# Double-buffering of the per-bin source block and a new interleave of the turn, convert, multiply, finish and store steps with the message sums

A Trainium2 kernel in raw Bass, reviewed for correctness before it was run.

## The reference

~~~python
import numpy as np
import jax
import jax.numpy as jnp
def _softmax(x, axis=-1):
    return jax.nn.softmax(x, axis=axis)
def _gelu(x):
    return jax.nn.gelu(x, approximate=True)
def _silu(x):
    return jax.nn.silu(x)
def _sigmoid(x):
    return jax.nn.sigmoid(x)
def _layernorm(x, axis=-1, eps=1e-05):
    m = jnp.mean(x, axis=axis, keepdims=True)
    v = jnp.var(x, axis=axis, keepdims=True)
    return (x - m) / jnp.sqrt(v + eps)
def _scatter_add(tgt, idx, src, axis=0):
    return tgt.at[idx].add(src)
def _segment_sum(src, seg, n):
    return jax.ops.segment_sum(src, seg, n)
kernel_name = 'mk_rec_standalone_d1_rec_r8_ecd686'
def setup_inputs(seed: int=0):
    np.random.seed(seed)
    _w = jnp.asarray
    def _rec_inputs():
        import jax
        import jax.numpy as jnp
        _rk = jax.random.key(seed)
        r_x = jax.random.randint(jax.random.fold_in(_rk, 1), (2500,), 0, 2500, jnp.int32)
        return r_x
    r_x = _rec_inputs()
    def _L0_rec_setup():
        import jax, jax.numpy as jnp
        import numpy as np
        N_NODES = 2500
        N_EDGES = 40000
        D_EMB = 1024
        N_HID = 1024
        N_CLASS = 40
        def _spmm(row, col, val, x):
            msg = val[:, None] * x[col]
            return jax.ops.segment_sum(msg, row, num_segments=N_NODES)
        def _ngcf_layer(row, col, val, x, W1, W2):
            support = _spmm(row, col, val, x)
            return support @ W1 + support * x @ W2
        key = jax.random.key(seed)
        ks = jax.random.split(key, 10)
        x = jnp.arange(N_NODES, dtype=jnp.int64)
        edge_row = jax.random.randint(ks[0], (N_EDGES,), 0, N_NODES, dtype=jnp.int32)
        edge_col = jax.random.randint(ks[1], (N_EDGES,), 0, N_NODES, dtype=jnp.int32)
        edge_val = jax.random.uniform(ks[2], (N_EDGES,), dtype=jnp.float32)
        emb = jax.random.normal(ks[3], (N_NODES, D_EMB), dtype=jnp.float32) * 0.02
        s1 = 1.0 / np.sqrt(D_EMB)
        s2 = 1.0 / np.sqrt(N_HID)
        W1a = jax.random.normal(ks[4], (D_EMB, N_HID), dtype=jnp.float32) * s1
        W2a = jax.random.normal(ks[5], (D_EMB, N_HID), dtype=jnp.float32) * s1
        W1h = jax.random.normal(ks[6], (D_EMB, N_HID), dtype=jnp.float32) * s1
        W2h = jax.random.normal(ks[7], (D_EMB, N_HID), dtype=jnp.float32) * s1
        W1o = jax.random.normal(ks[8], (N_HID, N_CLASS), dtype=jnp.float32) * s2
        W2o = jax.random.normal(ks[9], (N_HID, N_CLASS), dtype=jnp.float32) * s2
        return {'x': x, 'edge_row': edge_row, 'edge_col': edge_col, 'edge_val': edge_val, 'emb': emb, 'W1a': W1a, 'W2a': W2a, 'W1h': W1h, 'W2h': W2h, 'W1o': W1o, 'W2o': W2o}
    _L0_rec_all = _L0_rec_setup()
    _L0_rec_in = {k: v for k, v in _L0_rec_all.items() if k in ('edge_row', 'edge_col', 'edge_val', 'emb', 'W1a', 'W2a', 'W1h', 'W2h', 'W1o', 'W2o')}
    del _L0_rec_all
    return {'r_x': r_x, 'L0_rec_edge_row': _L0_rec_in['edge_row'], 'L0_rec_edge_col': _L0_rec_in['edge_col'], 'L0_rec_edge_val': _L0_rec_in['edge_val'], 'L0_rec_emb': _L0_rec_in['emb'], 'L0_rec_W1a': _L0_rec_in['W1a'], 'L0_rec_W2a': _L0_rec_in['W2a'], 'L0_rec_W1h': _L0_rec_in['W1h'], 'L0_rec_W2h': _L0_rec_in['W2h'], 'L0_rec_W1o': _L0_rec_in['W1o'], 'L0_rec_W2o': _L0_rec_in['W2o']}
def reference(r_x, L0_rec_edge_row, L0_rec_edge_col, L0_rec_edge_val, L0_rec_emb, L0_rec_W1a, L0_rec_W2a, L0_rec_W1h, L0_rec_W2h, L0_rec_W1o, L0_rec_W2o):
    import jax
    import jax.numpy as jnp
    def _L0_rec_ref(x, edge_row, edge_col, edge_val, emb, W1a, W2a, W1h, W2h, W1o, W2o):
        import jax, jax.numpy as jnp
        import numpy as np
        N_NODES = 2500
        N_EDGES = 40000
        D_EMB = 1024
        N_HID = 1024
        N_CLASS = 40
        def _spmm(row, col, val, x):
            msg = val[:, None] * x[col]
            return jax.ops.segment_sum(msg, row, num_segments=N_NODES)
        def _ngcf_layer(row, col, val, x, W1, W2):
            support = _spmm(row, col, val, x)
            return support @ W1 + support * x @ W2
        h1 = jax.nn.relu(_ngcf_layer(edge_row, edge_col, edge_val, emb, W1a, W2a))
        h2 = jax.nn.relu(_ngcf_layer(edge_row, edge_col, edge_val, emb, W1h, W2h))
        out = _ngcf_layer(edge_row, edge_col, edge_val, h2, W1o, W2o)
        return jax.nn.log_softmax(out, axis=1)
    y = _L0_rec_ref(r_x, L0_rec_edge_row, L0_rec_edge_col, L0_rec_edge_val, L0_rec_emb, L0_rec_W1a, L0_rec_W2a, L0_rec_W1h, L0_rec_W2h, L0_rec_W1o, L0_rec_W2o)
    return y
_drawn_inputs = setup_inputs
def setup_inputs(seed=0):
    import zlib
    import numpy as np
    out = dict(_drawn_inputs(seed))
    spreads = {}
    factors = {'L0_rec_edge_val': 4.305,
     'L0_rec_emb': 3.361,
     'L0_rec_W1h': 3.345,
     'L0_rec_W2h': 8.0,
     'L0_rec_W2o': 8.0}
    for name, (base, spread) in spreads.items():
        noise = np.random.default_rng([zlib.crc32(name.encode()), seed]).standard_normal(out[name].shape)
        drawn = base * np.exp(spread * noise) if base else spread * noise
        out[name] = jnp.asarray(drawn.astype(out[name].dtype))
    for name, factor in factors.items():
        out[name] = (out[name] * factor).astype(out[name].dtype)
    return out
~~~

## The kernel before

This version passed the check below.

~~~python
from contextlib import ExitStack
import concourse.bass as bass
from concourse import mybir
DT = mybir.dt
F32, F32R, I32, BF16, F16 = DT.float32, DT.float32r, DT.int32, DT.bfloat16, DT.float16
ALU = mybir.AluOpType
ACT = mybir.ActivationFunctionType
AXIS = mybir.AxisListType
P = 128
N_NODES, N_EDGES, D, N_CLASS = 2500, 40000, 1024, 40
M = 125
BINS = N_NODES // M
EP = 125
EJ = N_EDGES // EP
TILE = 128
PAIR = 2 * TILE
PAIRS = (N_EDGES + BINS * (PAIR - 1)) // PAIR
RAW = 8
W_RAW = 4
MSG = (4, 8)
ROUND = RAW // 2
PAIRS = -(-PAIRS // ROUND) * ROUND
TILES = 2 * PAIRS
KC = D // P
HALF = 512
N_FIELDS = 5
GROUP = 8
COL_MID = N_NODES // 2
UNITS = (KC, KC // 2)
TURN = ({0: [0, 1], 1: [2], 2: [3], 3: [4], 4: [5], 5: [6], 6: [7]}, {0: [0, 1], 3: [2], 4: [3]})
CONVERT = ({0: [0, 1], 2: [2], 3: [3], 4: [4], 5: [5], 6: [6], 7: [7]}, {2: [0], 3: [1], 6: [2], 7: [3]})
MULTIPLY = ({1: [0], 2: [1], 3: [2], 4: [3], 5: [4], 6: [5], 7: [6]}, {4: [0], 5: [1], 7: [2]})
STARTS, EXTRAS = 0, 32
MAX_PAIR = PAIRS - 1
def ngcf_kernel(nc, edge_row, edge_col, edge_val, emb, w1h, w2h, w1o, w2o, out):
    h2 = nc.dram_tensor("h2", (N_NODES, D), F32, kind="Internal").ap()
    sources = [emb, h2]
    source_blocks = [t.rearrange("(b p) d -> b p d", p=M) for t in sources]
    h2_blocks = source_blocks[1]
    with ExitStack() as ctx:
        def sb(name, shape, dt):
            return ctx.enter_context(nc.sbuf_tensor(name, shape, dt))
        def sem(name):
            return ctx.enter_context(nc.semaphore(name))
        slot_val = sb("slot_val", [P, TILES], F32)
        slot_row = sb("slot_row", [P, TILES], F32)
        slot_col = sb("slot_col", [P, TILES + RAW], I32)
        gather_idx = sb("gather_idx", [P, RAW], I32)
        iota_row = sb("iota_row", [P, P], F32)
        row_hot = sb("row_hot", [P, 2, P], F32R)
        ident = sb("ident", [P, P], F32)
        table = sb("table", [P, 64], I32)
        stat = sb("stat", [P, 2, BINS], F32)
        def layer_sb(memory, layer):
            def named(name, shape, dt):
                return memory.enter_context(nc.sbuf_tensor(f"{name}{layer}", shape, dt))
            with nc.sbuf_tensor(f"raw{layer}", [P, RAW, D], F32) as raw:
                pass
            return (raw, named("msg_lo", [P, RAW, D], F32R),
                    named("msg_hi", [P, MSG[layer], D], F32R),
                    named("support", [P, D], F32),
                    named("block", [P, D], F32))
        hidden = ExitStack()
        w_hi = hidden.enter_context(nc.sbuf_tensor("w_hi", [P, 2 * KC, D], F32R))
        w_lo = hidden.enter_context(nc.sbuf_tensor("w_lo", [P, 2 * KC, D], F32R))
        with ExitStack() as binning:
            def bin_sb(name, shape, dt):
                return binning.enter_context(nc.sbuf_tensor(name, shape, dt))
            w_raw = bin_sb("w_raw", [P, W_RAW, D], F32)
            edge = bin_sb("edge", [P, 8, EJ], F32)
            edge_16 = bin_sb("edge_16", [P, N_FIELDS + 1, EJ], F16)
            hot_hi = bin_sb("hot_hi", [P, 2, GROUP, TILES], F16)
            hot_place = bin_sb("hot_place", [P, P, GROUP], F16)
            hot_lo = bin_sb("hot_lo", [P, 2, N_FIELDS, P, GROUP], F16)
            iota_place = bin_sb("iota_place", [P, P, GROUP], F16)
            iota_hi = bin_sb("iota_hi", [P, TILES], F16)
            lower = bin_sb("lower", [P, P], F32)
            ones = bin_sb("ones", [P, P], F32)
            bin_stat = bin_sb("bin_stat", [P, 6, BINS], F32)
            bin_int = bin_sb("bin_int", [P, BINS], I32)
        e_row_i, e_col_i = edge[0:EP, 0].bitcast(I32), edge[0:EP, 1].bitcast(I32)
        e_pos_i, e_tmp_i = e_row_i, e_col_i
        e_val, e_rowf, e_bin, e_ind, e_scan, e_tmp = (edge[0:EP, n] for n in range(2, 8))
        e_rank, e_hi = e_rowf, e_ind
        fields_bf, fields_f16 = edge_16[0:EP, 0:3].bitcast(BF16), edge_16[0:EP, 3:5]
        e_rloc, e_colc, e_lo = (edge_16[0:EP, n] for n in range(3, 6))
        with hidden:
            memory_0 = layer_sb(hidden, 0)
            h_sb = hidden.enter_context(nc.sbuf_tensor("h_sb", [P, D], F32))
            conv_hi = hidden.enter_context(nc.sbuf_tensor("conv_hi", [P, 2, 2, P], F32R))
            conv_lo = hidden.enter_context(nc.sbuf_tensor("conv_lo", [P, 2, 2, P], F32R))
        memory_1 = layer_sb(ctx, 1)
        conv_f32 = sb("conv_f32", [P, 2, 4, P], F32)
        w_out = sb("w_out", [P, 2, KC, N_CLASS], F32)
        logits_sb = sb("logits", [P, BINS, N_CLASS], F32)
        exps_sb = sb("exps", [P, BINS, N_CLASS], F32)
        raws, msgs_lo, msgs_hi, supports, blocks = zip(memory_0, memory_1)
        h_out, logits, exps = h_sb[0:M], logits_sb[0:M], exps_sb[0:M]
        ps = ctx.enter_context(nc.psum_tensor("ps", [P, 8, HALF], F32))
        BASE_BANK, FIELD_BANK = 0, 1
        SUM_BANK, OUT_BANK, T_BANK = (0, 2), 4, 6
        edges_in, consts_ready, counts_ready, base_ready = (
            sem("edges_in"), sem("consts_ready"), sem("counts_ready"), sem("base_ready"))
        place_ready, hot_ready, hot_used, slots_ready = (
            sem("place_ready"), sem("hot_ready"), sem("hot_used"), sem("slots_ready"))
        w_in = [sem(f"w_in{s}") for s in range(W_RAW)]
        w_hi_ready, w_lo_ready, w_out_in = sem("w_hi_ready"), sem("w_lo_ready"), sem("w_out_in")
        dve_step = sem("dve_step")
        LAYERS = (0, 1)
        def both(name):
            return [sem(f"{name}{layer}") for layer in LAYERS]
        row_in = [[sem(f"row_in{layer}_{s}") for s in range(RAW)] for layer in LAYERS]
        idx_copied, gathered = both("idx_copied"), both("gathered")
        gathers_begun, copies_begun = both("gathers_begun"), both("copies_begun")
        msg_hi_ready, msg_lo_ready, row_hot_ready = both("msg_hi_ready"), both("msg_lo_ready"), both("row_hot_ready")
        slot_free = both("slot_free")
        block_in, support_ready, product_ready = both("block_in"), both("support_ready"), both("product_ready")
        turned, conv_hi_ready, conv_lo_ready = both("turned"), both("conv_hi_ready"), sem("conv_lo_ready")
        unit_done, out_ready = both("unit_done"), both("out_ready")
        h2_stored = sem("h2_stored")
        soft_step, exp_ready, ln_ready, result_ready, stored = (
            sem("soft_step"), sem("exp_ready"), sem("ln_ready"), sem("result_ready"), sem("stored"))
        def bin_bounds(eng, b):
            first = eng.value_load(table[0:1, bass.ds(STARTS + b, 1)], min_val=0, max_val=MAX_PAIR)
            extra = eng.value_load(table[0:1, bass.ds(EXTRAS + b, 1)], min_val=0, max_val=MAX_PAIR)
            return first, extra
        def total_pairs(eng):
            return eng.value_load(table[0:1, STARTS + BINS:STARTS + BINS + 1], min_val=2 * ROUND, max_val=PAIRS)
        def portion(eng, first, extra, c, pair):
            lo = eng.snap(first + 1 + ((extra * c + KC - 1) >> 3))
            hi = eng.snap(first + 1 + ((extra * (c + 1) + KC - 1) >> 3))
            with eng.If(lo < hi):
                with eng.Fori(lo, hi) as i:
                    pair(i.with_bounds(min_val=1, max_val=MAX_PAIR))
        def unit_chunks(layer, u):
            size = KC // UNITS[layer]
            return range(u * size, (u + 1) * size)
        def turned_unit(layer, u):
            n = 2 * KC // UNITS[layer]
            return ps[:, T_BANK + u % 2, 0:n * P].rearrange("p (s m) -> p s m", s=n)[:, :, 0:M]
        block_ctx = ctx.enter_context(nc.Block())
        @block_ctx.sync
        def _(sp):
            sp.dma_start(e_row_i, edge_row.rearrange("(p j) -> p j", p=EP)).then_inc(edges_in, 16)
            sp.dma_start(e_col_i, edge_col.rearrange("(p j) -> p j", p=EP)).then_inc(edges_in, 16)
            sp.dma_start(e_val, edge_val.rearrange("(p j) -> p j", p=EP)).then_inc(edges_in, 16)
            for q in range(2 * KC):
                if q >= W_RAW:
                    sp.wait_ge(w_lo_ready, q - W_RAW + 1)
                w = (w1h, w2h)[q // KC]
                c = q % KC
                sp.dma_start(w_raw[:, q % W_RAW, :], w[c * P:(c + 1) * P, :]).then_inc(w_in[q % W_RAW], 16)
            sp.wait_ge(slots_ready, 1)
            total = total_pairs(sp)
            for layer in LAYERS:
                if layer == 1:
                    sp.wait_ge(h2_stored, 16 * BINS)
                    for k, w in enumerate((w1o, w2o)):
                        sp.dma_start(w_out[:, k], w.rearrange("(c p) k -> p c k", p=P)).then_inc(w_out_in, 16)
                with sp.Fori(0, total, RAW // 2) as i:
                    for s in range(RAW):
                        sp.wait_ge(row_in[layer][s], i * (32 // RAW) + 16)
                        sp.sem_inc(gathered[layer], 1)
            sp.wait_ge(result_ready, 1)
            sp.dma_start(out.rearrange("(b p) k -> p b k", p=M), logits).then_inc(stored, 16)
            sp.wait_ge(stored, 16)
        @block_ctx.gpsimd
        def _(pool):
            nc.gpsimd.iota(iota_row[:], pattern=[[1, P]], base=0, channel_multiplier=0,
                           allow_small_or_imprecise_dtypes=True).then_inc(consts_ready, 1)
            nc.gpsimd.iota(iota_place[:], pattern=[[1, P], [0, GROUP]], base=0, channel_multiplier=0,
                           allow_small_or_imprecise_dtypes=True).then_inc(consts_ready, 1)
            nc.gpsimd.iota(iota_hi[:], pattern=[[1, TILES]], base=0, channel_multiplier=0,
                           allow_small_or_imprecise_dtypes=True).then_inc(consts_ready, 1)
            nc.gpsimd.memset(ones[:], 1.0).then_inc(consts_ready, 1)
            pool.wait_ge(consts_ready, 4)
            nc.gpsimd.affine_select(out=lower[:], in_=ones[:], compare_op=ALU.is_gt, fill=0.0, base=0,
                                    pattern=[[1, P]], channel_multiplier=-1).then_inc(consts_ready, 1)
            nc.gpsimd.affine_select(out=ident[:], in_=ones[:], compare_op=ALU.is_equal, fill=0.0, base=0,
                                    pattern=[[1, P]], channel_multiplier=-1).then_inc(consts_ready, 1)
            for q in range(2 * KC):
                pool.wait_ge(w_hi_ready, q + 1)
                nc.gpsimd.tensor_tensor(w_lo[:, q, :], w_raw[:, q % W_RAW, :], w_hi[:, q, :].bitcast(F32),
                                        ALU.subtract).then_inc(w_lo_ready, 1)
            pool.wait_ge(w_lo_ready, 2 * KC)
            pool.wait_ge(slots_ready, 1)
            total = total_pairs(pool)
            for layer in LAYERS:
                if layer == 1:
                    pool.wait_ge(idx_copied[0], total + 1)
                    pool.sem_inc(copies_begun[layer], 1)
                    pool.wait_ge(h2_stored, 16 * BINS)
                source = sources[layer]
                ahead = RAW // 2
                def copy_idx(i, h):
                    nc.gpsimd.tensor_copy(gather_idx[:, 2 * h:2 * h + 2],
                                          slot_col[:, bass.ds(i * 2, 2)]).then_inc(idx_copied[layer], 1)
                def gather_pair(i, h):
                    pool.wait_ge(idx_copied[layer], i + 1)
                    for s in range(2):
                        if not isinstance(i, int):
                            pool.wait_ge(slot_free[layer], i * 2 + s + 1 + MSG[layer] - RAW)
                        pool.sem_inc(gathers_begun[layer], 1)
                        nc.gpsimd.indirect_dma_start(
                            out=raws[layer][:, 2 * h + s, :], out_offset=None, in_=source,
                            in_offset=bass.IndirectOffsetOnAxis(ap=gather_idx[:, 2 * h + s:2 * h + s + 1], axis=0),
                        ).then_inc(row_in[layer][2 * h + s], 16)
                    if not isinstance(i, int) or i >= ahead - 1:
                        pool.wait_ge(gathered[layer], (i + 1 - ahead) * 2 + 2)
                        pool.sem_inc(copies_begun[layer], 1)
                        copy_idx(i + 1, (h + 1) % ahead)
                for h in range(ahead):
                    copy_idx(h, h)
                for h in range(ahead):
                    gather_pair(h, h)
                with pool.Fori(ahead, total, ahead) as i:
                    i = i.with_bounds(min_val=ahead, max_val=PAIRS - ahead)
                    for h in range(ahead):
                        gather_pair(i + h, h)
        @block_ctx.scalar
        def _(act):
            nc.scalar.preload_act_table_set("natural_log_exp_and_others")
            for q in range(2 * KC):
                act.wait_ge(w_in[q % W_RAW], 16 * (q // W_RAW + 1))
                nc.scalar.activation(w_hi[:, q, :], w_raw[:, q % W_RAW, :], ACT.Copy).then_inc(w_hi_ready, 1)
            act.wait_ge(slots_ready, 1)
            for layer in LAYERS:
                raw, msg_hi, support, block = raws[layer], msgs_hi[layer], supports[layer][0:M], blocks[layer][0:M]
                def load_block(w):
                    act.dma_start(block, source_blocks[layer][bass.ds(w, 1)].rearrange("o p d -> (o p) d")
                                  ).then_inc(block_in[layer], 16)
                def pair(i):
                    slot = act.snap((i & (MSG[layer] // 2 - 1)) * 2)
                    raw_slot = act.snap((i & (RAW // 2 - 1)) * 2)
                    for s in range(2):
                        act.wait_ge(gathered[layer], i * 2 + s + 1)
                        act.wait_ge(slot_free[layer], i * 2 + s + 1)
                        nc.scalar.activation(msg_hi[:, bass.ds(slot + s, 1), :].rearrange("p o d -> p (o d)"),
                                             raw[:, bass.ds(raw_slot + s, 1), :].rearrange("p o d -> p (o d)"),
                                             ACT.Copy, scale=slot_val[:, bass.ds(i * 2 + s, 1)],
                                             ).then_inc(msg_hi_ready[layer], 1)
                def convert(w, u):
                    q = w * UNITS[layer] + u
                    act.wait_ge(turned[layer], q + 1)
                    if not isinstance(q, int) or q >= 2:
                        act.wait_ge(unit_done[layer], q - 1)
                    nc.scalar.activation((conv_hi, conv_f32)[layer][:, u % 2, :, 0:M], turned_unit(layer, u),
                                         ACT.Copy).then_inc(conv_hi_ready[layer], 1)
                def finish(w):
                    act.wait_ge(unit_done[layer], (w + 1) * UNITS[layer])
                    if layer == 0:
                        if not isinstance(w, int) or w >= 1:
                            act.wait_ge(h2_stored, w * 16)
                        nc.scalar.activation(h_out, ps[0:M, OUT_BANK:OUT_BANK + 2, :].rearrange("p n d -> p (n d)"),
                                             ACT.Relu).then_inc(out_ready[layer], 1)
                    else:
                        nc.scalar.activation(logits[:, bass.ds(w, 1), :].rearrange("p o k -> p (o k)"),
                                             ps[0:M, OUT_BANK, 0:N_CLASS], ACT.Copy).then_inc(out_ready[layer], 1)
                def store(w):
                    if layer == 0:
                        act.wait_ge(out_ready[layer], w + 1)
                        act.dma_start(h2_blocks[bass.ds(w, 1)].rearrange("o p d -> (o p) d"), h_out
                                      ).then_inc(h2_stored, 16)
                def leave(b, parity, end, later):
                    act.wait_ge(slot_free[layer], end * 2 + MSG[layer])
                    if later:
                        act.wait_ge(turned[layer], (b - 1) * UNITS[layer])
                    nc.scalar.activation(
                        support, ps[0:M, SUM_BANK[1 - parity]:SUM_BANK[1 - parity] + 2, :].rearrange("p n d -> p (n d)"),
                        ACT.Copy).then_inc(support_ready[layer], 1)
                def step(b, parity, sums=True, multiplies=True):
                    w = b - 1
                    later = not isinstance(b, int) or b >= 2
                    if sums:
                        first, extra = bin_bounds(act, b)
                        pair(first)
                    end = first if sums else total_pairs(act)
                    if multiplies:
                        leave(b, parity, end, later)
                    for c in range(KC):
                        if sums:
                            portion(act, first, extra, c, pair)
                        if multiplies:
                            for u in CONVERT[layer].get(c, []):
                                convert(w, u)
                            if c == 0 and later:
                                finish(w - 1)
                            if c == 1 and later:
                                store(w - 1)
                    if multiplies and sums:
                        load_block(b)
                if layer == 1:
                    act.wait_ge(h2_stored, 16 * BINS)
                load_block(0)
                step(0, 0, multiplies=False)
                step(1, 1)
                with act.Fori(2, BINS, 2) as b:
                    b = b.with_bounds(min_val=2, max_val=BINS - 2)
                    step(b, 0)
                    step(b + 1, 1)
                step(BINS, 0, sums=False)
                finish(BINS - 1)
                store(BINS - 1)
            act.wait_ge(soft_step, 2)
            nc.scalar.activation(exps, logits, ACT.Exp).then_inc(exp_ready, 1)
            act.wait_ge(soft_step, 3)
            nc.scalar.activation(stat[0:M, 1, :], stat[0:M, 0, :], ACT.Ln).then_inc(ln_ready, 1)
        @block_ctx.vector
        def _(dve):
            steps = [0]
            def then(ins):
                steps[0] += 1
                ins.then_inc(dve_step, 1)
                dve.wait_ge(dve_step, steps[0])
            for layer in LAYERS:
                dve.sem_inc(slot_free[layer], MSG[layer])
            dve.wait_ge(edges_in, 48)
            for k in range(3):
                then(nc.vector.tensor_copy(fields_bf[:, k], e_val))
                if k < 2:
                    then(nc.vector.tensor_tensor(e_val, e_val, fields_bf[:, k], ALU.subtract))
            nc.vector.tensor_scalar(e_colc, e_col_i, -float(COL_MID), None, ALU.add)
            then(nc.vector.tensor_copy(e_rowf, e_row_i))
            then(nc.vector.tensor_scalar(e_bin, e_rowf, float(M), None, ALU.is_ge))
            for b in range(2, BINS):
                then(nc.vector.scalar_tensor_tensor(out=e_bin, in0=e_rowf, scalar=float(M * b), in1=e_bin,
                                                    op0=ALU.is_ge, op1=ALU.add))
            then(nc.vector.scalar_tensor_tensor(out=e_rloc, in0=e_bin, scalar=-float(M), in1=e_rowf,
                                                op0=ALU.mult, op1=ALU.add))
            then(nc.vector.memset(e_rank, 0.0))
            count = bin_stat[0:EP, 0, :]
            dve.wait_ge(consts_ready, 6)
            ones_row = ones[0:EP, 0:1].broadcast_to([EP, EJ])
            for b in range(BINS):
                then(nc.vector.tensor_scalar(e_ind, e_bin, float(b), None, ALU.is_equal))
                then(nc.vector.tensor_tensor_scan(e_scan, ones_row, e_ind, 0.0, ALU.mult, ALU.add))
                nc.vector.tensor_copy(count[:, b:b + 1], e_scan[:, EJ - 1:EJ])
                then(nc.vector.tensor_tensor(e_tmp, e_ind, e_scan, ALU.mult))
                then(nc.vector.tensor_tensor(e_rank, e_rank, e_tmp, ALU.add))
            dve.sem_inc(counts_ready, 1)
            dve.wait_ge(base_ready, 1)
            base = ps[0:EP, BASE_BANK, 0:BINS]
            totals = ps[:, BASE_BANK, 64:64 + BINS]
            pairs, incl, first, last = (bin_stat[:, k, :] for k in range(1, 5))
            off = bin_stat[0:EP, 5, :]
            then(nc.vector.tensor_scalar(bin_int[:], totals, float(PAIR - 1), None, ALU.add))
            then(nc.vector.tensor_scalar(bin_int[:], bin_int[:], 8, None, ALU.logical_shift_right))
            then(nc.vector.tensor_scalar(pairs, bin_int[:], 1.0, None, ALU.max))
            then(nc.vector.tensor_tensor_scan(incl, ones[:, 0:1].broadcast_to([P, BINS]), pairs, 0.0, ALU.mult, ALU.add))
            then(nc.vector.tensor_tensor(first, incl, pairs, ALU.subtract))
            then(nc.vector.tensor_scalar(bin_int[:, 0:1], incl[:, BINS - 1:BINS], float(ROUND - 1), None, ALU.add))
            then(nc.vector.tensor_scalar(bin_int[:, 0:1], bin_int[:, 0:1], -ROUND, None, ALU.bitwise_and))
            then(nc.vector.tensor_copy(incl[:, BINS - 1:BINS], bin_int[:, 0:1]))
            then(nc.vector.tensor_tensor(last, incl, first, ALU.subtract))
            nc.vector.tensor_copy(table[:, STARTS:STARTS + BINS], first)
            nc.vector.tensor_copy(table[:, STARTS + BINS:STARTS + BINS + 1], incl[:, BINS - 1:BINS])
            then(nc.vector.tensor_scalar(table[:, EXTRAS:EXTRAS + BINS], last, -1.0, None, ALU.add))
            then(nc.vector.scalar_tensor_tensor(out=off, in0=first[0:EP], scalar=float(PAIR), in1=base,
                                                op0=ALU.mult, op1=ALU.add))
            then(nc.vector.tensor_scalar(off, off, -1.0, None, ALU.add))
            for b in range(BINS):
                then(nc.vector.tensor_scalar(e_tmp, e_bin, float(b), off[:, b:b + 1], ALU.is_equal, ALU.mult))
                then(nc.vector.tensor_tensor(e_rank, e_rank, e_tmp, ALU.add))
            then(nc.vector.tensor_copy(e_pos_i, e_rank))
            then(nc.vector.tensor_scalar(e_tmp_i, e_pos_i, 7, None, ALU.logical_shift_right))
            then(nc.vector.tensor_copy(e_hi, e_tmp_i))
            then(nc.vector.tensor_scalar(e_tmp_i, e_pos_i, TILE - 1, None, ALU.bitwise_and))
            then(nc.vector.tensor_copy(e_lo, e_tmp_i))
            def hots(g, s, free):
                if free:
                    dve.wait_ge(hot_used, g - 1)
                if not isinstance(g, int) or g >= 1:
                    dve.wait_ge(hot_ready, g)
                columns = bass.ds(g * GROUP, GROUP)
                def by_place(values):
                    return values.unsqueeze(1).broadcast_to([EP, P, GROUP])
                nc.vector.tensor_tensor(hot_place[0:EP], iota_place[0:EP], by_place(e_lo[:, columns]),
                                        ALU.is_equal).then_inc(place_ready, 1)
                for u in range(GROUP):
                    nc.vector.tensor_scalar(hot_hi[0:EP, s, u, :], iota_hi[0:EP, :], e_hi[:, bass.ds(g * GROUP + u, 1)],
                                            None, ALU.is_equal)
                dve.wait_ge(place_ready, g + 1)
                for f in range(N_FIELDS):
                    to = hot_lo[0:EP, s, f]
                    last = nc.vector.tensor_tensor(
                        to.bitcast(BF16) if f < 3 else to, hot_place[0:EP],
                        by_place((fields_bf[:, f] if f < 3 else fields_f16[:, f - 3])[:, columns]), ALU.mult)
                last.then_inc(hot_ready, 1)
            for g in range(2):
                hots(g, g % 2, False)
            with dve.Fori(2, EJ // GROUP, 2) as g:
                g = g.with_bounds(min_val=2, max_val=EJ // GROUP - 2)
                for u in range(2):
                    hots(g + u, u, True)
            dve.wait_ge(hot_used, EJ // GROUP)
            slot_field = [ps[:, FIELD_BANK + f, 0:TILES] for f in range(N_FIELDS)]
            then(nc.vector.tensor_copy(slot_val[:], slot_field[0]))
            then(nc.vector.tensor_tensor(slot_val[:], slot_val[:], slot_field[1], ALU.add))
            then(nc.vector.tensor_tensor(slot_val[:], slot_val[:], slot_field[2], ALU.add))
            then(nc.vector.tensor_copy(slot_row[:], slot_field[3]))
            nc.vector.memset(slot_col[:, TILES:], 0)
            nc.vector.tensor_scalar(slot_col[:, 0:TILES], slot_field[4], float(COL_MID), None, ALU.add).then_inc(slots_ready, 1)
            for layer in LAYERS:
                raw, msg_lo, msg_hi = raws[layer], msgs_lo[layer], msgs_hi[layer]
                support, block = supports[layer][0:M], blocks[layer][0:M]
                def pair(i):
                    slot = dve.snap((i & (MSG[layer] // 2 - 1)) * 2)
                    raw_slot = dve.snap((i & (RAW // 2 - 1)) * 2)
                    for s in range(2):
                        dve.wait_ge(msg_hi_ready[layer], i * 2 + s + 1)
                        nc.vector.scalar_tensor_tensor(
                            out=msg_lo[:, bass.ds(raw_slot + s, 1), :].rearrange("p o d -> p (o d)"),
                            in0=raw[:, bass.ds(raw_slot + s, 1), :].rearrange("p o d -> p (o d)"),
                            scalar=slot_val[:, bass.ds(i * 2 + s, 1)],
                            in1=msg_hi[:, bass.ds(slot + s, 1), :].rearrange("p o d -> p (o d)").bitcast(F32),
                            op0=ALU.mult, op1=ALU.subtract).then_inc(msg_lo_ready[layer], 1)
                    for s in range(2):
                        dve.wait_ge(slot_free[layer], i * 2 + s + MSG[layer] - 1)
                        nc.vector.tensor_scalar(row_hot[:, s, :], iota_row[:], slot_row[:, bass.ds(i * 2 + s, 1)],
                                                None, ALU.is_equal).then_inc(row_hot_ready[layer], 1)
                def convert(w, u):
                    dve.wait_ge(conv_hi_ready[layer], w * UNITS[layer] + u + 1)
                    nc.vector.tensor_tensor(conv_lo[:, u % 2, :, 0:M], turned_unit(layer, u),
                                            conv_hi[:, u % 2, :, 0:M].bitcast(F32),
                                            ALU.subtract).then_inc(conv_lo_ready, 1)
                def step(b, parity, sums=True, multiplies=True):
                    if sums:
                        first, extra = bin_bounds(dve, b)
                        pair(first)
                    if multiplies:
                        dve.wait_ge(support_ready[layer], b)
                        dve.wait_ge(block_in[layer], b * 16)
                        nc.vector.tensor_tensor(block, support, block, ALU.mult).then_inc(product_ready[layer], 1)
                    for c in range(KC):
                        if sums:
                            portion(dve, first, extra, c, pair)
                        if multiplies:
                            if layer == 0:
                                for u in CONVERT[layer].get(c, []):
                                    convert(b - 1, u)
                if layer == 0:
                    dve.wait_ge(dve_step, steps[0])
                    dve.wait_ge(slots_ready, 1)
                step(0, 0, multiplies=False)
                step(1, 1)
                with dve.Fori(2, BINS, 2) as b:
                    b = b.with_bounds(min_val=2, max_val=BINS - 2)
                    step(b, 0)
                    step(b + 1, 1)
                step(BINS, 0, sums=False)
            dve.wait_ge(out_ready[1], BINS)
            maxima = stat[0:M, 0, :]
            nc.vector.tensor_reduce(maxima, logits, AXIS.X, ALU.max).then_inc(soft_step, 1)
            dve.wait_ge(soft_step, 1)
            nc.vector.tensor_tensor(logits, logits, maxima.unsqueeze(2).broadcast_to([M, BINS, N_CLASS]),
                                    ALU.subtract).then_inc(soft_step, 1)
            dve.wait_ge(exp_ready, 1)
            nc.vector.tensor_reduce(maxima, exps, AXIS.X, ALU.add).then_inc(soft_step, 1)
            dve.wait_ge(ln_ready, 1)
            nc.vector.tensor_tensor(logits, logits, stat[0:M, 1, :].unsqueeze(2).broadcast_to([M, BINS, N_CLASS]),
                                    ALU.subtract).then_inc(result_ready, 1)
        @block_ctx.tensor
        def _(pe):
            pe.wait_ge(consts_ready, 6)
            pe.wait_ge(counts_ready, 1)
            nc.tensor.matmul(ps[0:EP, BASE_BANK, 0:BINS], lower[0:EP, 0:EP], bin_stat[0:EP, 0, :], start=True, stop=True)
            nc.tensor.matmul(ps[:, BASE_BANK, 64:64 + BINS], ones[0:EP, :], bin_stat[0:EP, 0, :],
                             start=True, stop=True).then_inc(base_ready, 1)
            def scatter(g, s, first):
                pe.wait_ge(hot_ready, g + 1)
                for u in range(GROUP):
                    for f in range(N_FIELDS):
                        hot = hot_lo[0:EP, s, f, :, u]
                        last = nc.tensor.matmul(ps[:, FIELD_BANK + f, 0:TILES], hot.bitcast(BF16) if f < 3 else hot,
                                                hot_hi[0:EP, s, u, :], start=first and u == 0, stop=True,
                                                skip_group_check=True)
                last.then_inc(hot_used, 1)
            for g in range(2):
                scatter(g, g % 2, g == 0)
            with pe.Fori(2, EJ // GROUP, 2) as g:
                for u in range(2):
                    scatter(g + u, u, False)
            pe.wait_ge(slots_ready, 1)
            for layer in LAYERS:
                msg_hi, msg_lo = msgs_hi[layer], msgs_lo[layer]
                support, block = supports[layer][0:M], blocks[layer][0:M]
                def pair(i, parity, start):
                    slot = pe.snap((i & (MSG[layer] // 2 - 1)) * 2)
                    lo_slot = pe.snap((i & (RAW // 2 - 1)) * 2)
                    for s in range(2):
                        pe.wait_ge(msg_lo_ready[layer], i * 2 + s + 1)
                        pe.wait_ge(row_hot_ready[layer], i * 2 + s + 1)
                        for part, at in ((msg_hi, slot), (msg_lo, lo_slot)):
                            for n in range(2):
                                last = nc.tensor.matmul(
                                    ps[:, SUM_BANK[parity] + n, :], row_hot[:, s, :],
                                    part[:, bass.ds(at + s, 1), n * HALF:(n + 1) * HALF].rearrange("p o d -> p (o d)"),
                                    start=start and s == 0 and part is msg_hi, stop=True, skip_group_check=True)
                        last.then_inc(slot_free[layer], 1)
                conv_ready = (conv_lo_ready, conv_hi_ready[1])[layer]
                def turn(w, u):
                    q = w * UNITS[layer] + u
                    if not isinstance(q, int) or q >= 2:
                        pe.wait_ge(conv_ready, q - 1)
                    for k, (c, rows) in enumerate((c, rows) for c in unit_chunks(layer, u) for rows in (support, block)):
                        last = nc.tensor.transpose(ps[:, T_BANK + u % 2, k * P:k * P + M],
                                                   rows[:, c * P:(c + 1) * P], ident[0:M, 0:M])
                    last.then_inc(turned[layer], 1)
                def multiply(w, u):
                    pe.wait_ge(conv_ready, w * UNITS[layer] + u + 1)
                    if u == 0 and (not isinstance(w, int) or w >= 1):
                        pe.wait_ge(out_ready[layer], w)
                    for k, (c, of) in enumerate((c, of) for c in unit_chunks(layer, u) for of in range(2)):
                        if layer == 0:
                            hi, lo = conv_hi[:, u % 2, k, 0:M], conv_lo[:, u % 2, k, 0:M]
                            for x, y in ((hi, w_hi), (hi, w_lo), (lo, w_hi)):
                                for n in range(2):
                                    last = nc.tensor.matmul(
                                        ps[0:M, OUT_BANK + n, :], x, y[:, of * KC + c, n * HALF:(n + 1) * HALF],
                                        start=c == 0 and of == 0 and x is hi and y is w_hi, stop=True, skip_group_check=True)
                        else:
                            last = nc.tensor.matmul(ps[0:M, OUT_BANK, 0:N_CLASS], conv_f32[:, u % 2, k, 0:M],
                                                    w_out[:, of, c, :], start=c == 0 and of == 0, stop=True,
                                                    skip_group_check=True)
                    last.then_inc(unit_done[layer], 1)
                def step(b, parity, sums=True, multiplies=True):
                    if sums:
                        first, extra = bin_bounds(pe, b)
                        if not isinstance(b, int) or b >= 2:
                            pe.wait_ge(support_ready[layer], b - 1)
                        pair(first, parity, True)
                    if not isinstance(b, int) or b >= 2:
                        multiply(b - 2, UNITS[layer] - 1)
                    for c in range(KC):
                        if sums:
                            portion(pe, first, extra, c, lambda i: pair(i, parity, False))
                        if multiplies:
                            if c == 0:
                                pe.wait_ge(support_ready[layer], b)
                                pe.wait_ge(product_ready[layer], b)
                            for u in MULTIPLY[layer].get(c, []):
                                multiply(b - 1, u)
                            for u in TURN[layer].get(c, []):
                                turn(b - 1, u)
                if layer == 0:
                    pe.wait_ge(w_lo_ready, 2 * KC)
                else:
                    pe.wait_ge(w_out_in, 32)
                step(0, 0, multiplies=False)
                step(1, 1)
                with pe.Fori(2, BINS, 2) as b:
                    b = b.with_bounds(min_val=2, max_val=BINS - 2)
                    step(b, 0)
                    step(b + 1, 1)
                step(BINS, 0, sums=False)
                multiply(BINS - 1, UNITS[layer] - 1)
_INS = ["L0_rec_edge_row", "L0_rec_edge_col", "L0_rec_edge_val", "L0_rec_emb",
        "L0_rec_W1h", "L0_rec_W2h", "L0_rec_W1o", "L0_rec_W2o"]
def kernel(**inputs):
    import numpy as np
    import concourse.bacc as bacc
    from concourse.bass_utils import run_bass_kernel_spmd
    nc = bacc.Bacc("TRN2", target_bir_lowering=False, num_devices=1)
    arrays, args = {}, []
    for name in _INS:
        a = np.ascontiguousarray(inputs[name])
        arrays[f"in_{name}"] = a
        args.append(nc.dram_tensor(f"in_{name}", a.shape, mybir.dt.from_np(a.dtype), kind="ExternalInput").ap())
    out = nc.dram_tensor("out", (N_NODES, N_CLASS), F32, kind="ExternalOutput").ap()
    ngcf_kernel(nc, *args, out)
    return run_bass_kernel_spmd(nc, [arrays], core_ids=[0]).results[0]["out"]
~~~

## The change

The change gives each layer two halves of `block`, so that the source rows of bin b are fetched right after bin b-1's sums leave PSUM, instead of at the end of the step. The product and the transposes then use the half picked by the bin's parity. The TURN, CONVERT and MULTIPLY tables are respaced so that the conversions and matmuls of one bin spread evenly over the eight portions of the next bin's sums. `finish` and `store` move one portion later, giving the previous bin's last multiply time to end before ScalarE waits for it.

~~~diff
--- before.py
+++ after.py
@@ -26,11 +26,11 @@
 N_FIELDS = 5
 GROUP = 8
 COL_MID = N_NODES // 2
 UNITS = (KC, KC // 2)
-TURN = ({0: [0, 1], 1: [2], 2: [3], 3: [4], 4: [5], 5: [6], 6: [7]}, {0: [0, 1], 3: [2], 4: [3]})
-CONVERT = ({0: [0, 1], 2: [2], 3: [3], 4: [4], 5: [5], 6: [6], 7: [7]}, {2: [0], 3: [1], 6: [2], 7: [3]})
-MULTIPLY = ({1: [0], 2: [1], 3: [2], 4: [3], 5: [4], 6: [5], 7: [6]}, {4: [0], 5: [1], 7: [2]})
+TURN = ({0: [0, 1], 1: [2], 2: [3], 3: [4], 4: [5], 5: [6], 6: [7]}, {0: [0, 1], 2: [2], 4: [3]})
+CONVERT = ({1: [0], 2: [1], 3: [2], 4: [3], 5: [4], 6: [5], 7: [6, 7]}, {1: [0], 3: [1], 5: [2], 7: [3]})
+MULTIPLY = ({1: [0], 2: [1], 3: [2], 4: [3], 5: [4], 6: [5], 7: [6]}, {2: [0], 4: [1], 6: [2]})
 STARTS, EXTRAS = 0, 32
 MAX_PAIR = PAIRS - 1
 def ngcf_kernel(nc, edge_row, edge_col, edge_val, emb, w1h, w2h, w1o, w2o, out):
     h2 = nc.dram_tensor("h2", (N_NODES, D), F32, kind="Internal").ap()
@@ -58,9 +58,9 @@
                 pass
             return (raw, named("msg_lo", [P, RAW, D], F32R),
                     named("msg_hi", [P, MSG[layer], D], F32R),
                     named("support", [P, D], F32),
-                    named("block", [P, D], F32))
+                    named("block", [P, 2, D], F32))
         hidden = ExitStack()
         w_hi = hidden.enter_context(nc.sbuf_tensor("w_hi", [P, 2 * KC, D], F32R))
         w_lo = hidden.enter_context(nc.sbuf_tensor("w_lo", [P, 2 * KC, D], F32R))
         with ExitStack() as binning:
@@ -225,10 +225,10 @@
                 nc.scalar.activation(w_hi[:, q, :], w_raw[:, q % W_RAW, :], ACT.Copy).then_inc(w_hi_ready, 1)
             act.wait_ge(slots_ready, 1)
             for layer in LAYERS:
                 raw, msg_hi, support, block = raws[layer], msgs_hi[layer], supports[layer][0:M], blocks[layer][0:M]
-                def load_block(w):
-                    act.dma_start(block, source_blocks[layer][bass.ds(w, 1)].rearrange("o p d -> (o p) d")
+                def load_block(w, parity):
+                    act.dma_start(block[:, parity], source_blocks[layer][bass.ds(w, 1)].rearrange("o p d -> (o p) d")
                                   ).then_inc(block_in[layer], 16)
                 def pair(i):
                     slot = act.snap((i & (MSG[layer] // 2 - 1)) * 2)
                     raw_slot = act.snap((i & (RAW // 2 - 1)) * 2)
@@ -276,23 +276,23 @@
                         pair(first)
                     end = first if sums else total_pairs(act)
                     if multiplies:
                         leave(b, parity, end, later)
+                        if sums:
+                            load_block(b, parity)
                     for c in range(KC):
                         if sums:
                             portion(act, first, extra, c, pair)
                         if multiplies:
+                            if c == 1 and later:
+                                finish(w - 1)
                             for u in CONVERT[layer].get(c, []):
                                 convert(w, u)
-                            if c == 0 and later:
-                                finish(w - 1)
-                            if c == 1 and later:
+                            if c == 2 and later:
                                 store(w - 1)
-                    if multiplies and sums:
-                        load_block(b)
                 if layer == 1:
                     act.wait_ge(h2_stored, 16 * BINS)
-                load_block(0)
+                load_block(0, 0)
                 step(0, 0, multiplies=False)
                 step(1, 1)
                 with act.Fori(2, BINS, 2) as b:
                     b = b.with_bounds(min_val=2, max_val=BINS - 2)
@@ -429,9 +429,10 @@
                         pair(first)
                     if multiplies:
                         dve.wait_ge(support_ready[layer], b)
                         dve.wait_ge(block_in[layer], b * 16)
-                        nc.vector.tensor_tensor(block, support, block, ALU.mult).then_inc(product_ready[layer], 1)
+                        rows = block[:, 1 - parity]
+                        nc.vector.tensor_tensor(rows, support, rows, ALU.mult).then_inc(product_ready[layer], 1)
                     for c in range(KC):
                         if sums:
                             portion(dve, first, extra, c, pair)
                         if multiplies:
@@ -497,13 +498,13 @@
                                     part[:, bass.ds(at + s, 1), n * HALF:(n + 1) * HALF].rearrange("p o d -> p (o d)"),
                                     start=start and s == 0 and part is msg_hi, stop=True, skip_group_check=True)
                         last.then_inc(slot_free[layer], 1)
                 conv_ready = (conv_lo_ready, conv_hi_ready[1])[layer]
-                def turn(w, u):
+                def turn(w, parity, u):
                     q = w * UNITS[layer] + u
                     if not isinstance(q, int) or q >= 2:
                         pe.wait_ge(conv_ready, q - 1)
-                    for k, (c, rows) in enumerate((c, rows) for c in unit_chunks(layer, u) for rows in (support, block)):
+                    for k, (c, rows) in enumerate((c, rows) for c in unit_chunks(layer, u) for rows in (support, block[:, parity])):
                         last = nc.tensor.transpose(ps[:, T_BANK + u % 2, k * P:k * P + M],
                                                    rows[:, c * P:(c + 1) * P], ident[0:M, 0:M])
                     last.then_inc(turned[layer], 1)
                 def multiply(w, u):
@@ -540,9 +541,9 @@
                                 pe.wait_ge(product_ready[layer], b)
                             for u in MULTIPLY[layer].get(c, []):
                                 multiply(b - 1, u)
                             for u in TURN[layer].get(c, []):
-                                turn(b - 1, u)
+                                turn(b - 1, 1 - parity, u)
                 if layer == 0:
                     pe.wait_ge(w_lo_ready, 2 * KC)
                 else:
                     pe.wait_ge(w_out_in, 32)
~~~

## The check

The check is the build for the chip, then a run in the instruction-level simulator with its race detector on. The run must end, and the outputs must be finite and agree with the reference within bounds. The ways it can end:

A. it passes
B. a data race: two accesses to the same memory (SBUF, PSUM or DRAM) that nothing orders, a PSUM bank conflict among them
C. a semaphore race: a wait that different increments can meet, or an increment or clear that is not ordered with a wait and can change what the wait sees
D. deadlock or hang: instructions wait on each other for ever, whether the build finds the cycle, the simulator stops, or the run times out
E. NaN or inf turns up in an output or on the way
F. wrong values: finite, but they differ from the reference by more than the check allows
G. a read of memory that was never written or still holds another tile's data, or an access out of bounds
H. the build refuses the kernel: no space, an operand or instruction that the hardware rules do not allow, or a check of the builder such as low-precision accumulation
I. the chip stops the program with an error

## The review, before the run

**SBUF space.** Persistent tensors take 6752 bytes per partition, and `w_hi` plus `w_lo` take 131072. Layer 0 now takes 69632 (it was 65536), for 207456 in total. The binning phase already reached about 206.4 KB, and the Trainium skill's page "SBUF — State Buffer" gives about 208 KiB usable. It fits.

**New overlaps.** `conv_hi` and `conv_lo` move up by 4096 bytes, onto `iota_place`, `iota_hi`, `lower`, `ones`, `bin_stat` and `bin_int`.
- PE reads `lower`, `ones` and `bin_stat` before `base_ready`.
- DVE waits for `base_ready` and `consts_ready` 6, and raises `slots_ready` only after its own reads.
- ScalarE waits for `slots_ready`, and DVE's `conv_lo` write follows `conv_hi_ready`. Safe.
- Layer 1's shifted tensors stay inside the old `w_lo`, behind `h2_stored`. Safe.

**Parity.** Block w is loaded into half w % 2 by `load_block(0, 0)` and `load_block(b, parity)`. DVE uses `block[:, 1 - parity]` and PE uses `turn(b - 1, 1 - parity, u)`. Step 20 with parity 0 takes half 1 for w = 19. Correct.

**Reuse of a half.** Loading w = b overwrites w = b-2. `leave` first waits `turned >= (b - 1) * UNITS`, which covers every transpose of w = b-2 and, through `product_ready`, DVE's product. Safe.

**Schedule, layer 0.**
- PE turns units 0 and 1 at c0 and unit c+1 at c1 to c6; it multiplies unit c-1 at c1 to c7 and unit 7 in the next step.
- ScalarE and DVE convert unit c-1 at c1 to c7, and unit 7 also at c7.
- Convert 7 needs turn 7 and multiply 5, both at PE's c6. Turn 2 needs convert 0 at c1.
- `finish(w - 1)` at c1 needs the multiply at the head of PE's step. Multiply 0 at c1 needs that finish, which ScalarE issues before its converts.
- A pair at portion c needs only earlier pairs consumed. No cycle.

**Schedule, layer 1.** Turns are at c0, c0, c2 and c4, converts at c1, c3, c5 and c7, and multiplies at c2, c4, c6 and the next head. Each wait points to an earlier portion. T and OUT banks remain guarded by `conv_ready`, `unit_done` and `out_ready`.

**`h2_stored`.** `finish(w)` waits w*16 before `h_out` is overwritten, so one store is in flight. Safe.

**`block_in`, the least trusted place.** Both halves share one semaphore per layer. DVE waits `dve.wait_ge(block_in[layer], b * 16)`, meaning that blocks 0 to b-1 have landed.

Previously `load_block(b)` came after the converts of w = b-1. Those waited for `turned`, hence `product_ready` b, hence DVE's own wait for block b-1. Only one load was ever in flight.

Now the load of b follows `leave` directly. `leave` waits for `slot_free` and for `turned` of w = b-2, whose chain reaches only `block_in >= (b-1)*16`. Nothing on ScalarE waits for block b-1 before block b starts.

The first case is step 1. `load_block(0, 0)` has been issued, then `load_block(1, 1)` is issued with no wait on the first, while DVE waits for `block_in` 16. Either load, or a mix such as 8 + 8, can supply those 16. In step 2 the value 32 can come from blocks 0 and 1, or from block 0 plus block 2.

The Trainium skill's page "DMA: Bandwidth & Descriptors" says that completion is not FIFO per issuing engine and asks for one semaphore per in-flight slot. The kernel keeps that rule for `w_raw` and `raw` with `w_in[q % W_RAW]` and `row_in[layer][s]`. In simulated time the older load probably ends long before the next begins, so values would likely be right. A detector that reasons about ordering should still object. Two semaphores indexed by parity would close it.

**Numerics.** Arithmetic is unchanged.

Chances: A 20%, B 8%, C 64%, D 3%, E 0.5%, F 1%, G 1%, H 2%, I 0.5%.
Forecast: C.

## The result

The version failed with a semaphore race.

~~~text
SemaphoreRace: DVE (I-7357) waits for semaphore $148 block_in0 >= 16, which can be met by Activation (I-596) (incremented it to 16) and also by Activation (I-1349) (incremented it to 32): on hardware the wait may pass after either.
~~~

## The repair

A later version passed the same check. Against the failing version:

~~~diff
--- before.py
+++ after.py
@@ -114,7 +114,8 @@
         gathers_begun, copies_begun = both("gathers_begun"), both("copies_begun")
         msg_hi_ready, msg_lo_ready, row_hot_ready = both("msg_hi_ready"), both("msg_lo_ready"), both("row_hot_ready")
         slot_free = both("slot_free")
-        block_in, support_ready, product_ready = both("block_in"), both("support_ready"), both("product_ready")
+        block_in = [[sem(f"block_in{layer}_{parity}") for parity in range(2)] for layer in LAYERS]
+        support_ready, product_ready = both("support_ready"), both("product_ready")
         turned, conv_hi_ready, conv_lo_ready = both("turned"), both("conv_hi_ready"), sem("conv_lo_ready")
         unit_done, out_ready = both("unit_done"), both("out_ready")
         h2_stored = sem("h2_stored")
@@ -228,7 +229,7 @@
                 raw, msg_hi, support, block = raws[layer], msgs_hi[layer], supports[layer][0:M], blocks[layer][0:M]
                 def load_block(w, parity):
                     act.dma_start(block[:, parity], source_blocks[layer][bass.ds(w, 1)].rearrange("o p d -> (o p) d")
-                                  ).then_inc(block_in[layer], 16)
+                                  ).then_inc(block_in[layer][parity], 16)
                 def pair(i):
                     slot = act.snap((i & (MSG[layer] // 2 - 1)) * 2)
                     raw_slot = act.snap((i & (RAW // 2 - 1)) * 2)
@@ -429,7 +430,7 @@
                         pair(first)
                     if multiplies:
                         dve.wait_ge(support_ready[layer], b)
-                        dve.wait_ge(block_in[layer], b * 16)
+                        dve.wait_ge(block_in[layer][1 - parity], b * 8 + 8 * parity)
                         rows = block[:, 1 - parity]
                         nc.vector.tensor_tensor(rows, support, rows, ALU.mult).then_inc(product_ready[layer], 1)
                     for c in range(KC):
~~~

## Why

**The lines at fault.** The change makes two loads possible at once but leaves one semaphore per layer to count them. Every load ends in `.then_inc(block_in[layer], 16)`. DVE asks only for a total: `dve.wait_ge(block_in[layer], b * 16)`.

**Counting out the message.** `block_in0` is raised only by layer 0's `load_block`.
- The increment to 16 is the first load, `load_block(0, 0)`.
- The increment to 32 is the second load, `load_block(b, parity)` in `step(1, 1)`.
- A wait for 16 means b = 1, so the DVE wait is also in `step(1, 1)`.

In that step ScalarE runs `leave` and then, at once, `load_block(1, 1)`. With b = 1, `later` is false, so `leave` waits only for `slot_free`, which comes from PE's message sums. None of that depends on DVE having passed its `block_in` wait. DVE's wait may therefore still be pending when the second load counts up. Both increments can meet it, which is what the tool says.

**Later trips.** The same holds by reading. For b >= 2, `leave` adds `act.wait_ge(turned[layer], (b - 1) * UNITS[layer])`. That covers the transposes up to w = b-2, whose `product_ready` proves only that DVE passed `block_in >= (b-1)*16`. The load of b is then issued while the wait for b*16 may be open. Layer 1 runs the same code. The tool reported only the layer 0 case.

**Why the version before passed.** There `load_block(b)` stood at the end of the step, after the converts of w = b-1. Those wait for `turned` of w = b-1. PE makes those transposes only after `pe.wait_ge(product_ready[layer], b)`, and DVE raises that after its `block_in` wait. Each wait was passed before the next load was issued.

**The repair.** `block_in` becomes one semaphore per layer and half, the load raises `block_in[layer][parity]`, and DVE waits for `block_in[layer][1 - parity], b * 8 + 8 * parity`. The thresholds are right:
- b = 1: half 0, 16, the first load there (w = 0).
- b = 2: half 1, 16, the first load there (w = 1).
- b = 3: half 0, 32, the second load there (w = 2).
- b = 20: half 1, 160, the tenth load there (w = 19).

The next increment of a half's semaphore belongs to the load of w + 2, in step w + 2. `leave` there waits for `turned >= (w + 1) * UNITS`, which covers the transposes of w. These follow `product_ready`, and so DVE's wait for w. Only one load is open per semaphore, so the repair cures the ordering rather than silencing the check.

The three lines belong together. The separate `support_ready, product_ready = both(...)` line only splits an assignment. The new TURN, CONVERT and MULTIPLY tables, the moved `finish` and `store`, and the two halves of `block` are unchanged in the later version that passed, so they are not the fault.

**Not settled.** Moving `load_block` back to the end of the step should also restore the order, at the cost of the early fetch; that is not run. No run shows whether the failing version ever computed a wrong value.

## On a chip

It could do harm: the Trainium skill's "DMA: Bandwidth & Descriptors" says a ScalarE-issued DMA posts 16 − k of its 16 at once, with k the largest number up to 16 that divides the slowest dimensions, and 125 rows should give k = 5, so two loads in flight show at least 22 before any data lands and DVE's wait for 16 passes. The product would then read, and write over, a half that is still being filled; the same page reports stale data on trn2 from two DMAs sharing one semaphore. By the code the older load has a whole bin's sums in which to land first, so harm needs a slow load, and no chip run is shown.

## The review in hindsight

The forecast was right, and the tool named the place given the least trust. The deciding step was to ask what each wait in `leave` proves. The review found that its "chain reaches only `block_in >= (b-1)*16`", and compared that with the old position of `load_block(b)`, behind the converts. It then picked step 1, with DVE's wait for 16 and the loads of blocks 0 and 1, which are the wait and the two increments in the message. Its proposed cure, two semaphores indexed by parity, is the repair.

One detail is loose. The review says "a mix such as 8 + 8" can supply the 16. With 125 rows and k = 5, each load posts 11 at issue, so by that rule the total with both issued starts at 22 and an 8 + 8 split would not occur. The row count was in `M = 125`, and using it would have made the case stronger.

The sentence "Nothing on ScalarE waits for block b-1 before block b starts." holds by the code: neither the landing of block b-1 nor DVE's wait for it comes before the issue of block b.

## What to carry to other kernels

When a change gives a buffer a second half so that loads start earlier, check whether two loads can now be in flight on the semaphore that counts them; here the cure that passed was one semaphore per half. For each wait on that semaphore, find the next load that increments it and name the chain of waits that puts that load after this wait has passed or after the counted load has landed. If moving a load has cut that chain and nothing else orders the two loads, either load's increments can meet the wait even when every total is correct. After the split, recount the thresholds per half, including the first and last trips.
